# Tidying of shared helpers (the semaphore chain, the default part methods) and of the first-row handling in the pooled-attention normalise and turn steps

A Trainium2 kernel in raw Bass, reviewed for correctness before it was run.

## The reference

~~~python
import numpy as np
import jax
import jax.numpy as jnp
def _softmax(x, axis=-1):
    return jax.nn.softmax(x, axis=axis)
def _gelu(x):
    return jax.nn.gelu(x, approximate=True)
def _silu(x):
    return jax.nn.silu(x)
def _sigmoid(x):
    return jax.nn.sigmoid(x)
def _layernorm(x, axis=-1, eps=1e-05):
    m = jnp.mean(x, axis=axis, keepdims=True)
    v = jnp.var(x, axis=axis, keepdims=True)
    return (x - m) / jnp.sqrt(v + eps)
def _scatter_add(tgt, idx, src, axis=0):
    return tgt.at[idx].add(src)
def _segment_sum(src, seg, n):
    return jax.ops.segment_sum(src, seg, n)
kernel_name = 'mk_seq_postln_d2_jaxref_r4_adf02a'
def setup_inputs(seed: int=0):
    np.random.seed(seed)
    _w = jnp.asarray
    def _L0_attn_setup():
        import jax, jax.numpy as jnp
        import numpy as np
        B, S, D = (2, 1024, 512)
        LN_EPS = 1e-05
        key = jax.random.key(seed)
        ks = jax.random.split(key, 4)
        s = 0.02
        return {'hidden_states': jax.random.normal(ks[0], (B, S, D), jnp.float32), 'attention_mask': jnp.ones((B, S), jnp.int32), 'ln_g': jnp.ones((D,), jnp.float32), 'ln_b': jnp.zeros((D,), jnp.float32), 'Wq': jax.random.normal(ks[1], (D, D), jnp.float32) * s, 'bq': jnp.zeros((D,), jnp.float32), 'Wqa': jnp.zeros((D, D), jnp.float32), 'bqa': jnp.ones((D,), jnp.float32), 'Wk': jax.random.normal(ks[2], (D, D), jnp.float32) * s, 'bk': jnp.zeros((D,), jnp.float32), 'Wka': jnp.zeros((D, D), jnp.float32), 'bka': jnp.ones((D,), jnp.float32), 'Wv': jax.random.normal(ks[3], (D, D), jnp.float32) * s, 'bv': jnp.zeros((D,), jnp.float32)}
    _L0_attn_in = _L0_attn_setup()
    def _L0_ffn_setup():
        import jax, jax.numpy as jnp
        import numpy as np
        ZERO_POINT = 128.0
        def _dequant(wq, scale):
            return (wq.astype(jnp.float32) - ZERO_POINT) * scale[:, None]
        key = jax.random.key(seed)
        ks = jax.random.split(key, 7)
        H, I = (512, 2048)
        B, S = (2, 512)
        hidden_state = jax.random.normal(ks[0], (B, S, H), dtype=jnp.float32)
        gate_w = jax.random.randint(ks[1], (I, H), 0, 64, dtype=jnp.int32)
        up_w = jax.random.randint(ks[2], (I, H), 0, 64, dtype=jnp.int32)
        down_w = jax.random.randint(ks[3], (H, I), 0, 64, dtype=jnp.int32)
        gate_scale = jax.random.uniform(ks[4], (I,), dtype=jnp.float32) * 0.02
        up_scale = jax.random.uniform(ks[5], (I,), dtype=jnp.float32) * 0.02
        down_scale = jax.random.uniform(ks[6], (H,), dtype=jnp.float32) * 0.02
        return {'hidden_state': hidden_state, 'gate_w': gate_w, 'gate_scale': gate_scale, 'up_w': up_w, 'up_scale': up_scale, 'down_w': down_w, 'down_scale': down_scale}
    _L0_ffn_in = _L0_ffn_setup()
    def _L1_attn_setup():
        import jax, jax.numpy as jnp
        import numpy as np
        B, S, HID = (2, 512, 512)
        H, D, K = (16, 128, 4)
        ROPE_BASE = 1000000.0
        EPS_NORM = 1e-06
        def _silu(u):
            return u * jax.nn.sigmoid(u)
        def _causal_dwconv(x_bsc, w_ck):
            C, Kw = w_ck.shape
            y = jax.lax.conv_general_dilated(x_bsc.transpose(0, 2, 1), w_ck[:, None, :], (1,), [(Kw - 1, 0)], dimension_numbers=('NCH', 'OIH', 'NCH'), feature_group_count=C)
            return y.transpose(0, 2, 1)
        def _lag(u, s):
            if s == 0:
                return u
            pad = [(0, 0), (s, 0)] + [(0, 0)] * (u.ndim - 2)
            return jnp.pad(u, pad)[:, :u.shape[1]]
        key = jax.random.key(seed)
        ks = jax.random.split(key, 12)
        p = lambda k, shape: jax.random.normal(k, shape, jnp.float32) * 0.02
        x = jax.random.normal(ks[0], (B, S, HID), jnp.float32)
        return {'x': x, 'Wq': p(ks[1], (HID, H * D)), 'Wk': p(ks[2], (HID, H * D)), 'Wv': p(ks[3], (HID, H * D)), 'Wz': p(ks[4], (HID, H * D)), 'Wa': p(ks[5], (HID, H)), 'Wb': p(ks[6], (HID, H)), 'conv_q_w': p(ks[7], (H * D, K)), 'conv_k_w': p(ks[8], (H * D, K)), 'conv_v_w': p(ks[9], (H * D, K)), 'norm_w': jnp.ones((H * D,), jnp.float32), 'Wout': p(ks[10], (H * D, HID))}
    _L1_attn_in = _L1_attn_setup()
    def _L1_ffn_setup():
        import jax, jax.numpy as jnp
        import numpy as np
        GOLDEN_CENTER = 1.0 / np.e
        GOLDEN_LOWER = 0.5 - np.log(4.0 / 3.0)
        GOLDEN_UPPER = 0.5
        def _golden_weights(x, Wr, temperature):
            inh = jax.nn.sigmoid(x @ Wr / temperature)
            in_zone = (inh >= GOLDEN_LOWER) & (inh <= GOLDEN_UPPER)
            distance = jnp.abs(inh - GOLDEN_CENTER)
            weights = jnp.exp(-distance / 0.1) * in_zone.astype(x.dtype)
            wsum = jnp.sum(weights, axis=-1, keepdims=True)
            no_expert = wsum < 1e-08
            fb = jnp.exp(-distance / 0.3)
            _, top2 = jax.lax.top_k(fb, 2)
            fb_mask = jnp.sum(jax.nn.one_hot(top2, weights.shape[-1], dtype=x.dtype), axis=-2)
            fb_w = fb * fb_mask
            fb_w = fb_w / jnp.maximum(jnp.sum(fb_w, axis=-1, keepdims=True), 1e-08)
            weights = jnp.where(no_expert, fb_w, weights)
            weights = weights / jnp.maximum(jnp.sum(weights, axis=-1, keepdims=True), 1e-08)
            return weights
        key = jax.random.key(seed)
        ks = jax.random.split(key, 5)
        B, T, D, E, F = (2, 512, 512, 8, 512)
        s_in = 1.0 / np.sqrt(D)
        s_f = 1.0 / np.sqrt(F)
        return {'x': jax.random.normal(ks[0], (B, T, D), dtype=jnp.float32), 'Wg': jax.random.normal(ks[1], (E, D, F), dtype=jnp.float32) * s_in, 'Wu': jax.random.normal(ks[2], (E, D, F), dtype=jnp.float32) * s_in, 'Wd': jax.random.normal(ks[3], (E, F, D), dtype=jnp.float32) * s_f, 'Wr': jax.random.normal(ks[4], (D, E), dtype=jnp.float32) * s_in, 'temperature': jnp.ones((1,), dtype=jnp.float32)}
    _L1_ffn_in = _L1_ffn_setup()
    _d = {'L0_attn_hidden_states': _L0_attn_in['hidden_states'], 'L0_attn_attention_mask': _L0_attn_in['attention_mask'], 'L0_attn_ln_g': _L0_attn_in['ln_g'], 'L0_attn_ln_b': _L0_attn_in['ln_b'], 'L0_attn_Wq': _L0_attn_in['Wq'], 'L0_attn_bq': _L0_attn_in['bq'], 'L0_attn_Wqa': _L0_attn_in['Wqa'], 'L0_attn_bqa': _L0_attn_in['bqa'], 'L0_attn_Wk': _L0_attn_in['Wk'], 'L0_attn_bk': _L0_attn_in['bk'], 'L0_attn_Wka': _L0_attn_in['Wka'], 'L0_attn_bka': _L0_attn_in['bka'], 'L0_attn_Wv': _L0_attn_in['Wv'], 'L0_attn_bv': _L0_attn_in['bv'], 'L0_ffn_gate_w': _L0_ffn_in['gate_w'], 'L0_ffn_gate_scale': _L0_ffn_in['gate_scale'], 'L0_ffn_up_w': _L0_ffn_in['up_w'], 'L0_ffn_up_scale': _L0_ffn_in['up_scale'], 'L0_ffn_down_w': _L0_ffn_in['down_w'], 'L0_ffn_down_scale': _L0_ffn_in['down_scale'], 'L1_attn_Wq': _L1_attn_in['Wq'], 'L1_attn_Wk': _L1_attn_in['Wk'], 'L1_attn_Wv': _L1_attn_in['Wv'], 'L1_attn_Wz': _L1_attn_in['Wz'], 'L1_attn_Wa': _L1_attn_in['Wa'], 'L1_attn_Wb': _L1_attn_in['Wb'], 'L1_attn_conv_q_w': _L1_attn_in['conv_q_w'], 'L1_attn_conv_k_w': _L1_attn_in['conv_k_w'], 'L1_attn_conv_v_w': _L1_attn_in['conv_v_w'], 'L1_attn_norm_w': _L1_attn_in['norm_w'], 'L1_attn_Wout': _L1_attn_in['Wout'], 'L1_ffn_Wg': _L1_ffn_in['Wg'], 'L1_ffn_Wu': _L1_ffn_in['Wu'], 'L1_ffn_Wd': _L1_ffn_in['Wd'], 'L1_ffn_Wr': _L1_ffn_in['Wr'], 'L1_ffn_temperature': _L1_ffn_in['temperature']}
    _x0 = _d['L0_attn_hidden_states']
    _d['L0_attn_hidden_states'] = jax.random.normal(jax.random.fold_in(jax.random.key(seed), 1), (4, 512, 512), dtype=_x0.dtype)
    del _x0
    return _d
def reference(L0_attn_hidden_states, L0_attn_attention_mask, L0_attn_ln_g, L0_attn_ln_b, L0_attn_Wq, L0_attn_bq, L0_attn_Wqa, L0_attn_bqa, L0_attn_Wk, L0_attn_bk, L0_attn_Wka, L0_attn_bka, L0_attn_Wv, L0_attn_bv, L0_ffn_gate_w, L0_ffn_gate_scale, L0_ffn_up_w, L0_ffn_up_scale, L0_ffn_down_w, L0_ffn_down_scale, L1_attn_Wq, L1_attn_Wk, L1_attn_Wv, L1_attn_Wz, L1_attn_Wa, L1_attn_Wb, L1_attn_conv_q_w, L1_attn_conv_k_w, L1_attn_conv_v_w, L1_attn_norm_w, L1_attn_Wout, L1_ffn_Wg, L1_ffn_Wu, L1_ffn_Wd, L1_ffn_Wr, L1_ffn_temperature):
    def _L0_attn_ref(hidden_states, attention_mask, ln_g, ln_b, Wq, bq, Wqa, bqa, Wk, bk, Wka, bka, Wv, bv):
        import jax, jax.numpy as jnp
        import numpy as np
        B, S, D = (2, 1024, 512)
        LN_EPS = 1e-05
        mu = jnp.mean(hidden_states, axis=-1, keepdims=True)
        var = jnp.var(hidden_states, axis=-1, keepdims=True)
        h = (hidden_states - mu) * jax.lax.rsqrt(var + LN_EPS) * ln_g + ln_b
        lin = lambda x, W, b: x @ W.T + b
        scale = 1.0 / jnp.sqrt(jnp.float32(D))
        query = lin(h, Wq, bq)
        keys = lin(h, Wk, bk)
        values = lin(h, Wv, bv)
        qw = jnp.exp(lin(query, Wqa, bqa) * scale)
        qw = qw / jnp.cumsum(qw, axis=1)
        pooled_query = jnp.cumsum(qw * query, axis=1)
        mixed_keys = pooled_query * keys
        kw = jnp.exp(lin(mixed_keys, Wka, bka) * scale)
        kw = kw / jnp.cumsum(kw, axis=1)
        pooled_keys = jnp.cumsum(kw * mixed_keys, axis=1)
        return pooled_keys * values
    def _L0_ffn_ref(hidden_state, gate_w, gate_scale, up_w, up_scale, down_w, down_scale):
        import jax, jax.numpy as jnp
        import numpy as np
        ZERO_POINT = 128.0
        def _dequant(wq, scale):
            return (wq.astype(jnp.float32) - ZERO_POINT) * scale[:, None]
        Wg = _dequant(gate_w, gate_scale)
        Wu = _dequant(up_w, up_scale)
        Wd = _dequant(down_w, down_scale)
        g = jnp.einsum('bsh,ih->bsi', hidden_state, Wg)
        u = jnp.einsum('bsh,ih->bsi', hidden_state, Wu)
        h = jax.nn.silu(g) * u
        return jnp.einsum('bsi,hi->bsh', h, Wd)
    def _L1_attn_ref(x, Wq, Wk, Wv, Wz, Wa, Wb, conv_q_w, conv_k_w, conv_v_w, norm_w, Wout):
        import jax, jax.numpy as jnp
        import numpy as np
        B, S, HID = (2, 512, 512)
        H, D, K = (16, 128, 4)
        ROPE_BASE = 1000000.0
        EPS_NORM = 1e-06
        def _silu(u):
            return u * jax.nn.sigmoid(u)
        def _causal_dwconv(x_bsc, w_ck):
            C, Kw = w_ck.shape
            y = jax.lax.conv_general_dilated(x_bsc.transpose(0, 2, 1), w_ck[:, None, :], (1,), [(Kw - 1, 0)], dimension_numbers=('NCH', 'OIH', 'NCH'), feature_group_count=C)
            return y.transpose(0, 2, 1)
        def _lag(u, s):
            if s == 0:
                return u
            pad = [(0, 0), (s, 0)] + [(0, 0)] * (u.ndim - 2)
            return jnp.pad(u, pad)[:, :u.shape[1]]
        Bc, Sc, _ = x.shape
        q = _silu(x @ Wq)
        k = _silu(x @ Wk)
        v = _silu(x @ Wv)
        z = x @ Wz
        a = x @ Wa
        b = x @ Wb
        q = _causal_dwconv(q, conv_q_w)
        k = _causal_dwconv(k, conv_k_w)
        v = _causal_dwconv(v, conv_v_w)
        q = q.reshape(Bc, Sc, H, D)
        k = k.reshape(Bc, Sc, H, D)
        v = v.reshape(Bc, Sc, H, D)
        inv = 1.0 / ROPE_BASE ** (jnp.arange(0, D, 2, dtype=jnp.float32) / D)
        fr = jnp.arange(Sc, dtype=jnp.float32)[:, None] * inv[None, :]
        cos = jnp.concatenate([jnp.cos(fr), jnp.cos(fr)], -1)[None, :, None, :]
        sin = jnp.concatenate([jnp.sin(fr), jnp.sin(fr)], -1)[None, :, None, :]
        def rot_half(u):
            u1, u2 = jnp.split(u, 2, axis=-1)
            return jnp.concatenate([-u2, u1], axis=-1)
        q = q * cos + rot_half(q) * sin
        k = k * cos + rot_half(k) * sin
        q = q / jnp.maximum(jnp.linalg.norm(q, axis=-1, keepdims=True), 1e-12)
        k = k / jnp.maximum(jnp.linalg.norm(k, axis=-1, keepdims=True), 1e-12)
        scale = 1.0 / D ** 0.5
        out = jnp.zeros_like(v)
        for s in range(K):
            k_s = _lag(k, s)
            v_s = _lag(v, s)
            a_s = _lag(a, s)
            attn = jnp.einsum('bshd,bshd->bsh', q, k_s) * scale
            gate = jax.nn.sigmoid(a_s * b)
            out = out + (attn * gate)[..., None] * v_s
        out = out.reshape(Bc, Sc, H * D)
        rms = jax.lax.rsqrt(jnp.mean(out * out, axis=-1, keepdims=True) + EPS_NORM)
        out = out * rms * norm_w * _silu(z)
        return out @ Wout
    def _L1_ffn_ref(x, Wg, Wu, Wd, Wr, temperature):
        import jax, jax.numpy as jnp
        import numpy as np
        GOLDEN_CENTER = 1.0 / np.e
        GOLDEN_LOWER = 0.5 - np.log(4.0 / 3.0)
        GOLDEN_UPPER = 0.5
        def _golden_weights(x, Wr, temperature):
            inh = jax.nn.sigmoid(x @ Wr / temperature)
            in_zone = (inh >= GOLDEN_LOWER) & (inh <= GOLDEN_UPPER)
            distance = jnp.abs(inh - GOLDEN_CENTER)
            weights = jnp.exp(-distance / 0.1) * in_zone.astype(x.dtype)
            wsum = jnp.sum(weights, axis=-1, keepdims=True)
            no_expert = wsum < 1e-08
            fb = jnp.exp(-distance / 0.3)
            _, top2 = jax.lax.top_k(fb, 2)
            fb_mask = jnp.sum(jax.nn.one_hot(top2, weights.shape[-1], dtype=x.dtype), axis=-2)
            fb_w = fb * fb_mask
            fb_w = fb_w / jnp.maximum(jnp.sum(fb_w, axis=-1, keepdims=True), 1e-08)
            weights = jnp.where(no_expert, fb_w, weights)
            weights = weights / jnp.maximum(jnp.sum(weights, axis=-1, keepdims=True), 1e-08)
            return weights
        weights = _golden_weights(x, Wr, temperature)
        gate = jnp.einsum('btd,edf->betf', x, Wg)
        up = jnp.einsum('btd,edf->betf', x, Wu)
        h = jax.nn.silu(gate) * up
        e_out = jnp.einsum('betf,efd->betd', h, Wd)
        out = jnp.einsum('bte,betd->btd', weights, e_out)
        return out
    x = L0_attn_hidden_states
    x = _layernorm(x + _L0_attn_ref(x, L0_attn_attention_mask, L0_attn_ln_g, L0_attn_ln_b, L0_attn_Wq, L0_attn_bq, L0_attn_Wqa, L0_attn_bqa, L0_attn_Wk, L0_attn_bk, L0_attn_Wka, L0_attn_bka, L0_attn_Wv, L0_attn_bv), axis=-1)
    x = _layernorm(x + _L0_ffn_ref(x, L0_ffn_gate_w, L0_ffn_gate_scale, L0_ffn_up_w, L0_ffn_up_scale, L0_ffn_down_w, L0_ffn_down_scale), axis=-1)
    x = _layernorm(x + _L1_attn_ref(x, L1_attn_Wq, L1_attn_Wk, L1_attn_Wv, L1_attn_Wz, L1_attn_Wa, L1_attn_Wb, L1_attn_conv_q_w, L1_attn_conv_k_w, L1_attn_conv_v_w, L1_attn_norm_w, L1_attn_Wout), axis=-1)
    x = _layernorm(x + _L1_ffn_ref(x, L1_ffn_Wg, L1_ffn_Wu, L1_ffn_Wd, L1_ffn_Wr, L1_ffn_temperature), axis=-1)
    return x
_drawn_inputs = setup_inputs
def setup_inputs(seed=0):
    import zlib
    import numpy as np
    out = dict(_drawn_inputs(seed))
    spreads = {'L0_attn_ln_g': (1.0, 0.2),
     'L0_attn_ln_b': (0.0, 0.1),
     'L0_attn_bq': (0.0, 0.1),
     'L0_attn_Wqa': (0.0, 0.312),
     'L0_attn_bqa': (1.0, 0.6),
     'L0_attn_bk': (0.0, 0.1),
     'L0_attn_Wka': (0.0, 0.295),
     'L0_attn_bka': (1.0, 0.6),
     'L0_attn_bv': (0.0, 0.1),
     'L1_attn_norm_w': (1.0, 0.6)}
    factors = {'L1_attn_Wa': 7.663, 'L1_attn_Wb': 8.0}
    for name, (base, spread) in spreads.items():
        noise = np.random.default_rng([zlib.crc32(name.encode()), seed]).standard_normal(out[name].shape)
        drawn = base * np.exp(spread * noise) if base else spread * noise
        out[name] = jnp.asarray(drawn.astype(out[name].dtype))
    for name, factor in factors.items():
        out[name] = (out[name] * factor).astype(out[name].dtype)
    return out
~~~

## The kernel before

This version passed the check below.

Parts that the change does not touch are left out, as marked.

~~~python
import math
from contextlib import ExitStack, contextmanager
import numpy as np
import concourse.bass as bass
from concourse import mybir
F32 = mybir.dt.float32
F32R = mybir.dt.float32r
I32 = mybir.dt.int32
ALU = mybir.AluOpType
ACT = mybir.ActivationFunctionType
AX = mybir.AxisListType
P = 128
BATCH, SEQ, HID = 4, 512, 512
TOK = BATCH * SEQ
KC = HID // P
NTT = TOK // P
TPB = SEQ // P
HEADS, HDIM, LAGS = 16, 128, 4
INNER = 2048
EXPERTS, EXPERT_WIDTH = 8, 512
UNIT = 256
FPU = UNIT // P
LN_EPS = 1e-5
RMS_EPS = 1e-6
ROPE_BASE = 1000000.0
def f32(ap):
    return ap.bitcast(F32)
def product(pe, out, left, right, first=True, last=True):
    n = len(left)
    for k in range(n):
        (lh, ll), (rh, rl) = left[k], right[k]
        pe.matmul(out, lh, rh, start=first and k == 0, stop=False)
        pe.matmul(out, lh, rl, start=False, stop=False)
        done = pe.matmul(out, ll, rh, start=False, stop=last and k == n - 1)
    return done
class Sems:
    def __init__(self, nc, prefix):
        self.nc, self.prefix = nc, prefix
    def __call__(self, name):
        return self.nc.alloc_semaphore(name=f"{self.prefix}_{name}")
@contextmanager
def phase(nc):
    with nc.cleanup_on_exit(), ExitStack() as ctx:
        yield ctx
def wait_apart(eng, sem, value):
    eng.wait_ge(sem, value)
    if not isinstance(value, int):
        eng.nop(nofuse=True)
class Chain:
    def __init__(self, eng, sem, base=0, apart=False):
        self.eng, self.sem, self.n, self.base, self.apart = eng, sem, 0, base, apart
    def link(self, ins):
        ins.then_inc(self.sem, 1)
        self.n += 1
        (wait_apart if self.apart else type(self.eng).wait_ge)(self.eng, self.sem, self.base + self.n)
class Part:
    def early(self, sp):
        pass
    early_scalar = sync = scalar = vector = gpsimd = tensor = early
class Norm(Part):
    def __init__(self, nc, ctx, name, mem, rows=None, banks=None, normalise=True, rms=None, store=None,
                 then=None):
        sem = Sems(nc, name)
        self.mem, self.normalise, self.turn, self.rms, self.store = mem, normalise, banks is not None, rms, store
        self.rows, self.then = rows, then
        self.turned = banks and [b.rearrange("p (k n) -> p k n", n=P) for b in banks]
        small = lambda what, shape: ctx.enter_context(nc.sbuf_tensor(f"{name}_{what}", shape, F32))
        self.stats, self.mv = small("stats", [P, TPB, 6]), small("mv", [P, TPB, 2])
        self.std, self.rstd = small("std", [P, TPB]), small("rstd", [P, TPB])
        if rms:
            self.ms = small("ms", [P, NTT])
            self.saved, self.res, self.ssum = rms
            self.s_ms = sem("ms")
            self.s_root = sem("root")
            self.s_res = sem("res")
            self.s_sum = sem("sum")
        self.s_stat = sem("stat")
        self.s_aggr = sem("aggr")
        self.s_var = sem("var")
        self.s_std = sem("std")
        self.s_row = sem("row")
        self.s_xn = sem("xn")
        self.s_turn = sem("turn")
        self.s_hi = sem("hi")
        self.s_lo = sem("lo")
# ... lines 86 to 88 left out
    def load(self, sp, g):
        for t in range(TPB):
            sp.dma_start(self.res[t], self.saved[:, bass.ds((g * TPB + t) * HID, HID)]).then_inc(self.s_res, 16)
    def early(self, sp):
        if self.rms:
            self.load(sp, 0)
    def sync(self, sp):
        if self.rms:
            with sp.Fori(1, BATCH) as g:
                wait_apart(sp, self.s_sum, g * TPB)
                self.load(sp, g)
        if self.store is not None:
            with sp.Fori(0, BATCH) as g:
                wait_apart(sp, self.s_row, g * TPB + TPB)
# ... lines 103 to 123 left out
    def put(self, dve, g, t):
        if self.normalise:
            self.normalised(dve, g, t, self.rows[t]).then_inc(self.s_xn, 1)
        else:
            dve.tensor_copy(self.rows[t], self.row(g, t)).then_inc(self.s_xn, 1)
    def vector(self, dve):
        dve.sem_inc(self.s_lo, TPB)
        if self.rms:
# ... lines 132 to 164 left out
    def root(self, pool, g):
        wait_apart(pool, self.s_var, g + 1)
        pool.tensor_tensor(self.rstd[:, :], self.std[:, :], self.mem["minus_half"][:, 0:TPB],
                           ALU.pow).then_inc(self.s_std, 1)
    def gpsimd(self, pool, between):
        half = self.mem["minus_half"]
        if self.rms:
# ... lines 172 to 180 left out
    def scalar(self, act, between=None):
        if self.turn:
            for g in range(BATCH):
                if between and g == 1:
# ... lines 185 to 193 left out
            if self.then:
                self.then.scalar_row(act, BATCH - 1)
    def tensor(self, pe):
        if self.turn:
            for g in range(BATCH):
                for t in range(TPB):
# ... lines 200 to 216 left out
def gated_units(nc, name, mem, w_gate, w_up, w_down, units, before, name_after, scales=None, expert_weight=None,
                store=None):
    x_tok, xT_hi, xT_lo = mem["x_tok"], mem["xT_hi"], mem["xT_lo"]
    quantised = scales is not None
    with phase(nc) as ctx:
        sem = Sems(nc, name)
        def sb(what, shape, dt=F32):
            return ctx.enter_context(nc.sbuf_tensor(f"{name}_{what}", shape, dt))
        def bank(what):
            return ctx.enter_context(nc.psum_tensor(f"{name}_{what}", [P, 512], F32))
        W = KC * UNIT
        raw = [[sb(f"raw{p}{m}", [P, W], I32 if quantised else F32) for m in range(3)] for p in range(2)]
        w_hi = [[sb(f"whi{p}{m}", [P, W], F32R) for m in range(3)] for p in range(2)]
        w_lo = [[sb(f"wlo{p}{m}", [P, W], F32R) for m in range(3)] for p in range(2)]
# ... lines 231 to 234 left out
        if quantised:
# ... lines 236 to 238 left out
            flat = [[raw[p][m][:, :].bitcast(F32) for m in range(3)] for p in range(2)]
        else:
            flat = [[raw[p][m][:, :] for m in range(3)] for p in range(2)]
        G = [bank(f"G{r}") for r in range(2)]
        U = [bank(f"U{r}") for r in range(2)]
        D = [bank(f"D{r}") for r in range(TPB)]
# ... lines 245 to 263 left out
        NB = 2
        CH = FPU * BATCH
        def rotated(eng, before, body):
            before()
            with eng.Fori(0, units // 2 - 1) as i:
                body(i, False)
            body(units // 2 - 1, True)
        def weight_split_hi(act, pair, u, p):
            for m in range(3):
# ... lines 273 to 277 left out
        with nc.Block() as block:
            @block.sync
            def _(sp):
                if quantised:
                    for t, src in ((scale_gate, scales[0]), (scale_up, scales[1]), (scale_down, scales[2])):
                        sp.dma_start(t[:, :], src).then_inc(s_const, 16)
                def load(u, p):
                    for m, w in enumerate((w_gate, w_up, w_down)):
                        src = w[u, :, :] if isinstance(u, int) else w[bass.ds(u, 1), :, :].rearrange("a p n -> (a p) n")
                        sp.dma_start(raw[p][m][:, :], src).then_inc(s_raw[p], 16)
                for part in ahead:
                    part.early(sp)
                load(0, 0)
                for part in ahead:
                    part.sync(sp)
                sp.wait_ge(s_ahead, 1)
                load(1, 1)
                with sp.Fori(1, units // 2) as i:
                    for p in range(2):
                        wait_apart(sp, s_wlo, (2 * i + (p - 1)) * 3)
                        load(2 * i + p, p)
                after.sync(sp)
            @block.tensor
            def _(pe):
# ... lines 302 to 373 left out
            def _(pool):
# ... lines 375 to 381 left out
                def body(i, last):
                    for p in range(2):
                        for t in range(BATCH):
                            for f in range(FPU):
                                r = (2 * i + p) * CH + (t * FPU + f)
                                pool.wait_ge(s_hhi, r + 1)
                                pool.tensor_tensor(in_lo[t % 2][:, f, :], inner[f][:, :],
                                                   f32(in_hi[t % 2][:, f, :]), ALU.subtract).then_inc(s_hlo, 1)
                            if t == 1 and not (last and p):
                                weight_split_lo(2 * i + p + 1, 1 - p)
                            if last and p and t:
# ... lines 393 to 395 left out
                rotated(pool, lambda: None, body)
            @block.vector
            def _(dve):
                dve.sem_inc(s_h, NB)
# ... lines 400 to 410 left out
                def inner_chunks(u, t, p):
                    for f in range(FPU):
# ... lines 413 to 416 left out
                        if quantised:
                            ins = dve.scalar_tensor_tensor(inner[f][:, :], U[f][:, :],
                                                           scale_up[:, bass.ds(u * FPU + f, 1)], gated[f][:, :],
                                                           op0=ALU.mult, op1=ALU.mult)
                        else:
                            ins = dve.tensor_tensor(inner[f][:, :], U[f][:, :], gated[f][:, :], ALU.mult)
                        ins.then_inc(s_h, 1)
                def add(u, t, p, e):
                    for tt in range(TPB):
# ... lines 426 to 430 left out
                        if expert_weight is None:
                            ins = dve.tensor_tensor(row, D[tt][:, :], row, ALU.add)
                        else:
                            ins = dve.scalar_tensor_tensor(row, D[tt][:, :],
                                                           expert_weight[:, bass.ds(e + j * EXPERTS, 1)], row,
                                                           op0=ALU.mult, op1=ALU.add)
                        ins.then_inc(s_acc, 1)
                for part in ahead:
                    part.vector(dve)
                if quantised:
                    dve.wait_ge(s_const, 48)
# ... lines 442 to 445 left out
                def body(i, last):
                    steps = [(2 * i + p, t, p) for p in range(2) for t in range(BATCH)]
                    for n, (u, t, p) in enumerate(steps):
                        if n + 1 < len(steps):
                            inner_chunks(*steps[n + 1])
                        elif not last:
                            inner_chunks(2 * i + 2, 0, 0)
                        if quantised and t == 0 and not (last and p):
                            dequantise(i + p, 1 - p)
                        if last and p and t:
# ... lines 456 to 459 left out
                rotated(dve, lambda: inner_chunks(0, 0, 0), body)
def until(eng, sem, value):
    if not isinstance(value, int) or value > 0:
        eng.wait_ge(sem, value)
def pooled_attention(nc, mem, x, w, biases):
    x_tok, ident = mem["x_tok"], mem["ident"]
    NAMES = ("q", "qa", "k", "ka", "v")
    SCALE = 1.0 / math.sqrt(HID)
    with phase(nc) as ctx:
        sem = Sems(nc, "pool")
        def sb(what, shape, dt=F32):
            return ctx.enter_context(nc.sbuf_tensor(f"pool_{what}", shape, dt))
# ... lines 472 to 487 left out
        banks = [ctx.enter_context(nc.psum_tensor(f"pool_bank{j}", [P, SEQ], F32)) for j in range(4)]
        turned = [ctx.enter_context(nc.psum_tensor(f"pool_turned{j}", [P, TPB, P], F32)) for j in range(2)]
        back = [ctx.enter_context(nc.psum_tensor(f"pool_back{j}", [P, HID], F32)) for j in range(2)]
        G_, B_, BQ, BQA, BK, BKA, BV = (lambda k, n=n: col[:, n * KC + k:n * KC + k + 1] for n in range(7))
        staging = {"q": qf, "k": kf, "qa": mixed, "v": vf, "ka": res}
        ORDER = ("q", "k", "qa", "v", "ka")
# ... lines 494 to 519 left out
        ROW = 4 * KC
        FRONT, SLOT = 3 * KC, 5 * KC
        def place(kind, b, m):
            if isinstance(b, int) and b == 0 and kind in ("q", "k", "qa"):
                return ("q", "k", "qa").index(kind) * KC + m
            if isinstance(b, int) and b == BATCH - 1 and kind == "ka":
                return FRONT + b * SLOT + KC + m
            own = b if kind in ("v", "ka") else b - 1
            return FRONT + own * SLOT + ("v", "q", "ka", "k", "qa").index(kind) * KC + m
        def step(b, m, n):
            return b * ROW + (m // 2 * 8 + n * 2 + m % 2)
        def in_slots(eng, prologue, slot):
            prologue()
            slot(0, 1)
            with eng.Fori(1, BATCH - 1) as i:
                slot(i, i + 1)
            slot(BATCH - 1, None)
        def later(b):
            return not isinstance(b, int) or b > 0
        with nc.Block() as block:
            @block.sync
            def _(sp):
                view = x_tok[:, :].rearrange("p (j n) -> p j n", n=HID)
# ... lines 543 to 554 left out
                for b in range(1, BATCH):
                    row(b)
            @block.tensor
            def _(pe):
                def weights_ready(n):
                    at = ORDER.index(n)
                    pe.wait_ge(s_wlo_p if at % 2 else s_wlo_d, at // 2 + 1)
                def chunks(kind, b, rh, rl):
                    for m in range(KC):
                        at = place(kind, b, m)
                        until(pe, s_ev, at - 3)
                        product(pe, banks[m][:, :],
                                [(w_hi[kind][:, k, m * P:(m + 1) * P], w_lo[kind][:, k, m * P:(m + 1) * P])
                                 for k in range(KC)],
                                [(rh[:, k, :], rl[:, k, :]) for k in range(KC)]).then_inc(s_mm, 1)
                def turn(b):
                    pe.wait_ge(s_n1, b * N1 + N1)
                    for k in range(KC):
# ... lines 573 to 582 left out
                def prologue():
                    turn(0)
                    weights_ready("q")
                    queries(0)
# ... lines 587 to 600 left out
                def slot(b, nxt):
                    chunks("v", b, h_hi, h_lo)
                    if nxt is not None:
                        turn(nxt)
                        queries(nxt)
                    if later(b):
                        turn_back(b - 1)
                    pe.wait_ge(s_mlo, b * KC + KC)
                    chunks("ka", b, m_hi, m_lo)
                    if nxt is not None:
                        chunks("k", nxt, h_hi, h_lo)
                        query_weights(nxt)
                in_slots(pe, prologue, slot)
                turn_back(BATCH - 1)
            @block.scalar
            def _(act):
                act.wait_ge(s_col, 16)
                for n, c in ((0, 3), (1, 5)):
                    act.activation(scaled[:, n * KC:(n + 1) * KC], col[:, c * KC:(c + 1) * KC], ACT.Copy,
                                   scale=SCALE).then_inc(s_scaled, 1)
                act.wait_ge(s_scaled, 2)
                def split_hi(n):
                    act.wait_ge(s_raw[n], 16)
                    act.activation(w_hi[n][:, :, :], staging[n][:, :, :], ACT.Copy).then_inc(s_whi, 1)
                def bank(kind, b, m):
                    act.wait_ge(s_mm, place(kind, b, m) + 1)
                    return banks[m][:, :]
                def turn(b, first=False):
                    for k in range(KC):
                        act.wait_ge(s_t, b * KC + (k + 1))
                        until(act, s_hlo, b * KC + (k - 1))
                        act.activation(hf[k % 2][:, :], turned[k % 2][:, :, :].rearrange("p a b -> p (a b)"),
                                       ACT.Identity, bias=B_(k), scale=G_(k)).then_inc(s_hf, 1)
                        act.wait_ge(s_hf, b * KC + (k + 1))
                        if not first:
                            act.wait_ge(s_mm, place("v", b - 1, KC - 1) + 1)
                        act.activation(h_hi[:, k, :], hf[k % 2][:, :], ACT.Copy).then_inc(s_hhi, 1)
                def queries(b):
                    for m in range(KC):
                        src = bank("q", b, m)
                        until(act, s_gain["qa"], b * KC)
                        act.activation(qf[:, m, :], src, ACT.Identity, bias=BQ(m)).then_inc(s_ev, 1)
                def split_queries(b):
                    for m in range(KC):
                        act.wait_ge(s_ev, place("q", b, m) + 1)
                        if later(b):
                            act.wait_ge(s_mm, place("ka", b - 1, KC - 1) + 1)
                        act.activation(m_hi[:, m, :], qf[:, m, :], ACT.Copy).then_inc(s_qhi, 1)
                def keys(b):
                    for m in range(KC):
                        src = bank("k", b, m)
                        until(act, s_out["qa"], b * KC)
                        act.activation(kf[:, m, :], src, ACT.Identity, bias=BK(m)).then_inc(s_ev, 1)
                def exponentials(kind, b, column, other, rows_of_other):
                    for m in range(KC):
                        src = bank(kind, b, m)
                        if later(rows_of_other):
                            act.wait_ge(s_out[other], (rows_of_other - 1) * KC + (m + 1))
                        act.activation(expw[m][:, :], src, ACT.Exp, bias=scaled[:, column + m:column + m + 1],
                                       scale=SCALE).then_inc(s_ev, 1)
                def split_mixed(b):
                    for m in range(KC):
                        act.wait_ge(s_out["qa"], b * KC + (m + 1))
                        act.wait_ge(s_mm, place("qa", b, KC - 1) + 1)
                        act.activation(m_hi[:, m, :], mixed[:, m, :], ACT.Copy).then_inc(s_mhi, 1)
                def prologue():
                    split_hi("q")
                    turn(0, True)
                    split_hi("k")
                    queries(0)
                    split_queries(0)
                    split_hi("qa")
                    keys(0)
                    split_hi("v")
                    split_hi("ka")
                    exponentials("qa", 0, 0, "ka", 0)
                def slot(b, nxt):
                    for m in range(KC):
                        src = bank("v", b, m)
                        until(act, s_out["ka"], b * KC)
                        act.activation(vf[:, m, :], src, ACT.Identity, bias=BV(m)).then_inc(s_ev, 1)
                    if nxt is not None:
                        turn(nxt)
                        queries(nxt)
                    split_mixed(b)
                    exponentials("ka", b, KC, "qa", b + 1)
                    if nxt is not None:
                        split_queries(nxt)
                        keys(nxt)
                        exponentials("qa", nxt, 0, "ka", nxt)
                in_slots(act, prologue, slot)
            @block.gpsimd
            def _(pool):
                def weight_lo(at):
# ... lines 695 to 722 left out
                def slot(b, nxt):
                    if nxt is not None:
                        root(nxt, s_n1, N1, var, rstd, s_r1)
                    gain("qa", b, 0, qf)
                    if nxt is not None:
                        split_h(nxt)
                    result("qa", b, 0, kf, mixed)
                    gain("qa", b, 1, qf)
                    result("qa", b, 1, kf, mixed)
                    split_lo(s_mhi, s_mlo, m_hi, m_lo, lambda m: mixed[:, m, :], b)
                    if later(b):
                        root(b - 1, s_n2, N2, var2, rstd2, s_r2)
                    gain("ka", b, 0, mixed)
                    if nxt is not None:
                        split_lo(s_qhi, s_qlo, m_hi, m_lo, lambda m: qf[:, m, :], nxt)
                    until(pool, s_b, b * TPB)
                    result("ka", b, 0, vf, res)
                    gain("ka", b, 1, mixed)
                    result("ka", b, 1, vf, res)
                in_slots(pool, prologue, slot)
                root(BATCH - 1, s_n2, N2, var2, rstd2, s_r2)
            @block.vector
            def _(dve):
                dve.sem_inc(s_add, 2)
                def row(b, t):
                    return x_tok[:, (b * TPB + t) * HID:(b * TPB + t + 1) * HID] if isinstance(b, int) else \
                        x_tok[:, bass.ds(b * (TPB * HID) + t * HID, HID)]
                def weight_lo(at):
                    n = ORDER[at]
                    dve.wait_ge(s_whi, at + 1)
                    dve.tensor_tensor(w_lo[n][:, :, :], staging[n][:, :, :], f32(w_hi[n][:, :, :]),
                                      ALU.subtract).then_inc(s_wlo_d, 1)
                def first_norm(b, first=False):
                    wait_apart(dve, s_x, b * 16 + 16)
                    at = b * N1
                    for t in range(TPB):
                        dve.bn_stats(stats[:, t, :], row(b, t)).then_inc(s_n1, 1)
                    for t in range(TPB):
                        wait_apart(dve, s_n1, at + (t + 1))
                        dve.bn_aggr(mv[:, t, :], stats[:, t, :]).then_inc(s_n1, 1)
                    for t in range(TPB):
                        dve.wait_ge(s_n1, at + (TPB + t + 1))
                        dve.tensor_scalar(var[:, t:t + 1], mv[:, t, 1:2], LN_EPS, None, ALU.add).then_inc(s_n1, 1)
                    dve.wait_ge(s_r1, b + 1)
                    if not first:
                        dve.wait_ge(s_t, b * KC)
                    for t in range(TPB):
                        dve.tensor_scalar(xn[:, t, :], row(b, t), mv[:, t, 0:1], rstd[:, t:t + 1],
                                          ALU.subtract, ALU.mult).then_inc(s_n1, 1)
                def pooling(kind, b, out):
                    every = ones[:, :].to_broadcast([P, SEQ])
                    done = s_step[kind]
                    def own(m, n):
                        dve.wait_ge(done, step(b, m, n) + 1)
                    for pair in range(KC // 2):
                        both = [(m, expw[m][:, :], out[:, m, :]) for m in (2 * pair, 2 * pair + 1)]
                        for m, e, c in both:
                            dve.wait_ge(s_ev, place(kind, b, m) + 1)
                            dve.tensor_tensor_scan(c, every, e, 0.0, ALU.mult, ALU.add).then_inc(done, 1)
                        for m, e, c in both:
                            own(m, 0)
                            dve.reciprocal(c, c).then_inc(done, 1)
                        for m, e, c in both:
                            own(m, 1)
                            dve.wait_ge(s_gain[kind], b * KC + (m + 1))
                            dve.tensor_tensor(c, e, c, ALU.mult).then_inc(done, 1)
                        for m, e, c in both:
                            own(m, 2)
                            dve.tensor_tensor_scan(e, every, c, 0.0, ALU.mult, ALU.add).then_inc(done, 1)
                def second_norm(b):
                    at = b * N2
                    for t in range(TPB):
                        dve.wait_ge(s_b, b * TPB + (t + 1))
                        dve.tensor_tensor(row(b, t), row(b, t), back[t % 2][:, :], ALU.add).then_inc(s_add, 1)
                        wait_apart(dve, s_add, b * TPB + (t + 3))
                        dve.bn_stats(stats2[:, t, :], row(b, t)).then_inc(s_n2, 1)
                    for t in range(TPB):
                        wait_apart(dve, s_n2, at + (t + 1))
                        dve.bn_aggr(mv2[:, t, :], stats2[:, t, :]).then_inc(s_n2, 1)
                    for t in range(TPB):
                        dve.wait_ge(s_n2, at + (TPB + t + 1))
                        dve.tensor_scalar(var2[:, t:t + 1], mv2[:, t, 1:2], LN_EPS, None, ALU.add).then_inc(s_n2, 1)
                    dve.wait_ge(s_r2, b + 1)
                    for t in range(TPB):
                        dve.tensor_scalar(row(b, t), row(b, t), mv2[:, t, 0:1], rstd2[:, t:t + 1],
                                          ALU.subtract, ALU.mult).then_inc(s_n2, 1)
                def prologue():
                    dve.memset(ones[:, :], 1.0).then_inc(s_ones, 1)
                    dve.wait_ge(s_ones, 1)
                    first_norm(0, True)
                    weight_lo(0)
                    weight_lo(2)
                    weight_lo(4)
                def slot(b, nxt):
                    if nxt is not None:
                        first_norm(nxt)
                    pooling("qa", b, mixed)
                    if later(b):
                        second_norm(b - 1)
                    pooling("ka", b, res)
                in_slots(dve, prologue, slot)
                second_norm(BATCH - 1)
class Projection(Part):
    def __init__(self, nc, ctx, name, mem, w, n, by_token, n_tok, parts, plain, banks, by_feature=None):
        sem = Sems(nc, name)
        self.mem, self.w, self.n, self.n_tok = mem, w, n, n_tok
        self.by_token, self.by_feature = by_token, by_feature
        (self.w_hi, self.w_lo), (self.w_f, self.rows) = parts, plain
        self.prod, self.turned = banks
        self.s_w, self.s_hi, self.s_lo = sem("w"), sem("hi"), sem("lo")
        self.s_p = sem("p")
# ... lines 834 to 836 left out
        self.s_out = sem("out")
    def early(self, sp):
        sp.dma_start(self.w_f, self.w).then_inc(self.s_w, 16)
    def early_scalar(self, act):
        act.wait_ge(self.s_w, 16)
        act.activation(self.w_hi, self.w_f, ACT.Copy).then_inc(self.s_hi, 1)
    def split(self, pool):
        pool.wait_ge(self.s_hi, 1)
        pool.tensor_tensor(self.w_lo, self.w_f, f32(self.w_hi), ALU.subtract).then_inc(self.s_lo, 1)
    def sync(self, sp):
        if self.by_feature is not None:
            with sp.Fori(0, BATCH) as b:
                wait_apart(sp, self.s_r, b + 1)
                sp.dma_start(self.by_feature[:, bass.ds(b * SEQ, SEQ)], self.rows[0:self.n, :]).then_inc(self.s_out, 16)
            sp.wait_ge(self.s_out, 16 * BATCH)
    def product_row(self, pe, b):
        xT_hi, xT_lo = self.mem["xT_hi"], self.mem["xT_lo"]
        cols = slice(b * SEQ, (b + 1) * SEQ)
        if b:
            pe.wait_ge(self.s_r, b)
        else:
            pe.wait_ge(self.s_lo, 1)
        product(pe, self.prod, [(self.w_hi[:, k * P:(k + 1) * P], self.w_lo[:, k * P:(k + 1) * P]) for k in range(KC)],
                [(xT_hi[:, k, cols], xT_lo[:, k, cols]) for k in range(KC)]).then_inc(self.s_p, 1)
    def scalar_row(self, act, b):
        act.wait_ge(self.s_p, b + 1)
        if b:
            act.wait_ge(self.s_t, b)
            if self.by_feature is not None:
                act.wait_ge(self.s_out, 16 * b)
        act.activation(self.rows, self.prod, ACT.Copy).then_inc(self.s_r, 1)
    def turn_row(self, pe, b):
        pe.wait_ge(self.s_r, b + 1)
        for t in range(TPB):
            at = (b * TPB + t) * self.n_tok
            last = pe.matmul(self.turned[:, at:at + self.n_tok], self.rows[:, t * P:(t + 1) * P],
                             self.mem["ident"][:, 0:self.n_tok], start=True, stop=True)
        last.then_inc(self.s_t, 1)
    def vector(self, dve):
        dve.wait_ge(self.s_t, BATCH)
        dve.tensor_copy(self.by_token, self.turned[:, 0:NTT * self.n_tok]).then_inc(self.s_c, 1)
        dve.wait_ge(self.s_c, 1)
        if self.by_feature is not None:
            dve.wait_ge(self.s_out, 16 * BATCH)
    def tensor(self, pe):
        pe.wait_ge(self.s_c, 1)
def lagged_attention(nc, mem, w_heads, w_out, conv, norm_w, tables, band, lag_a, lag_b, saved, before):
    x_tok, xT_hi, xT_lo, ident = mem["x_tok"], mem["xT_hi"], mem["xT_lo"], mem["ident"]
    PAD = LAGS - 1
    BAND = P + PAD
    STEPS = HEADS * BATCH
    CONV = LAGS
    SPLIT_AT = {1: (0, 1), 2: (2, 3), 3: (4,)}
    with phase(nc) as ctx:
        sem = Sems(nc, "lag")
        def sb(what, shape, dt=F32):
            return ctx.enter_context(nc.sbuf_tensor(f"lag_{what}", shape, dt))
        def bank(what, shape=(P, SEQ)):
            return ctx.enter_context(nc.psum_tensor(f"lag_{what}", list(shape), F32))
# ... lines 896 to 920 left out
        A, B = bank("A"), bank("B")
        scores = bank("scores", (P, TPB, 256))
        NORM_AT = 160
        VT, O = bank("VT"), bank("O")
        OP = [bank(f"OP{j}") for j in range(2)]
# ... lines 926 to 953 left out
        s_acc = sem("acc")
        def slots(eng, task):
            def slot(i, c):
                steps = []
                for lag in range(4):
                    ok = not isinstance(i, int) or 0 <= 8 * i + c - lag < STEPS
                    steps.append(Step(i, c - lag) if ok else None)
                task(*steps)
            for c in range(3):
                slot(0, c)
            with eng.Fori(0, STEPS // 8 - 1) as i:
                for c in range(3, 11):
                    slot(i, c)
            for c in range(3, 11):
                slot(STEPS // 8 - 1, c)
        class Step:
            def __init__(self, i, c):
                if not isinstance(i, int):
                    self.s, self.head = i * 8 + c, i * 2 + c // BATCH
                else:
                    self.s, self.head = 8 * i + c, 2 * i + c // BATCH
                self.b, self.buf, self.wbuf = c % BATCH, c % 2, (c // BATCH) % 2
                self.known = isinstance(i, int)
            def past(self, eng, sem_, per=1, back=1):
                until(eng, sem_, (self.s - (back - 1)) * per)
            def past_apart(self, eng, sem_):
                self.past(eng, sem_)
                if not self.known:
                    eng.nop(nofuse=True)
            def now(self, eng, sem_, per=1, part=None):
                eng.wait_ge(sem_, self.s * per + (per if part is None else part))
        def next_head(st):
            return not st.known or st.head + 1 < HEADS
        def at(t, col):
            return t[:, bass.ds(col, 1)]
        with nc.Block() as block:
            @block.sync
            def _(sp):
                def load(head):
                    one = slice(head, head + 1) if isinstance(head, int) else bass.ds(head, 1)
                    sp.dma_start(raw[:, :, :, :].rearrange("p a k n -> p (a k n)"),
                                 w_heads[one, :, :].rearrange("a p n -> (a p) n")).then_inc(s_raw, 16)
                    sp.dma_start(raw_out[:, :], w_out[one, :, :].rearrange("a p n -> (a p) n")).then_inc(s_raw, 16)
                for part in ahead:
                    part.early(sp)
                load(0)
                for t, src in ((cos_sin[:, :, :].rearrange("p a n -> p (a n)"), tables), (band_t[:, :], band),
# ... lines 1001 to 1003 left out
                for part in ahead:
                    part.sync(sp)
                def task(f, l1, l2, l3):
                    if f:
# ... lines 1008 to 1011 left out
                        row = f.head + HEADS
                        src = lag_b[slice(row, row + 1) if isinstance(row, int) else bass.ds(row, 1),
                                    f.b * SEQ:(f.b + 1) * SEQ]
                        sp.dma_start(b_row[:, 0:SEQ], src.to_broadcast([P, SEQ])).then_inc(s_b, 16)
                        for n, c in enumerate((cq, ck)):
                            f.now(sp, s_cqk, 8, 7 + n)
                            if not f.known:
                                sp.nop(nofuse=True)
                            f.past(sp, s_rot, 4)
                            for half in range(2):
                                to, of = half * 64, 64 - half * 64
                                sp.dma_start(swapped[n][to:to + 64, :], c[of:of + 64, :]).then_inc(s_swap[n], 16)
                slots(sp, task)
            @block.tensor
            def _(pe):
                def projection(st, n, out, done):
# ... lines 1028 to 1290 left out
class Route(Part):
    CENTER, LOWER, UPPER = 1.0 / math.e, 0.5 - math.log(4.0 / 3.0), 0.5
    def __init__(self, nc, ctx, logits, temperature, number):
        sem = Sems(nc, "route")
        def small(what, shape):
            return ctx.enter_context(nc.sbuf_tensor(f"route_{what}", shape, F32))[:, :]
# ... lines 1297 to 1305 left out
        self.temperature, self.number = temperature, number
    def early(self, sp):
        sp.dma_start(self.num, self.number).then_inc(self.s_in, 16)
        sp.dma_start(self.temp, self.temperature.rearrange("(a n) -> a n", a=1).to_broadcast([P, 1])).then_inc(self.s_in, 16)
# ... lines 1310 to 1317 left out
    def vector(self, dve):
# ... lines 1319 to 1321 left out
        CENTER, LOWER, UPPER, E = self.CENTER, self.LOWER, self.UPPER, EXPERTS
# ... lines 1323 to 1361 left out
def program(nc, a, out):
    lag_b = nc.dram_tensor("lag_b_scratch", [2 * HEADS, TOK], F32, kind="Internal").ap()
    saved = nc.dram_tensor("residual_scratch", [P, NTT * HID], F32, kind="Internal").ap()
    with ExitStack() as ctx:
        mem = {}
        for name, shape in (("x_tok", [P, NTT * HID]), ("ident", [P, P]), ("minus_half", [P, NTT])):
            mem[name] = ctx.enter_context(nc.sbuf_tensor(name, shape, F32))
        s_id = ctx.enter_context(nc.semaphore("s_ident"))
# ... lines 1370 to 1378 left out
        for name in ("xT_hi", "xT_lo"):
            mem[name] = ctx.enter_context(nc.sbuf_tensor(name, [P, KC, TOK], F32R))
# ... lines 1381 to 1385 left out
        with nc.sbuf_tensor("lag_a", [P, NTT * HEADS], F32) as lag_a, nc.sbuf_tensor("ssum", [P, NTT * HEADS], F32) as ssum:
# ... lines 1387 to 1393 left out
            with nc.sbuf_tensor("expert_weight", [P, NTT * EXPERTS], F32) as expert_weight:
# ... lines 1395 to 1404 left out
def kernel(**inputs):
# ... lines 1406 to 1456 left out
    for name, t in arrays.items():
        host["in_" + name] = np.ascontiguousarray(t)
        dram[name] = nc.dram_tensor("in_" + name, t.shape, mybir.dt.from_np(t.dtype), kind="ExternalInput").ap()
    out = nc.dram_tensor("out", (TOK, HID), F32, kind="ExternalOutput").ap()
# ... lines 1461 to 1464 left out
~~~

## The change

The edit removes options and flags that the program is not meant to need. `Chain` becomes a plain counter that always waits on the value it has just produced, and `Part` no longer offers a default `gpsimd` method. In pooled attention, `turn` and `first_norm` decide from the row index with `later(b)` whether an earlier row must be waited for, so the caller no longer passes a `first` flag. The instruction stream should stay the same.

~~~diff
--- before.py
+++ after.py
@@ -46,18 +46,18 @@
     eng.wait_ge(sem, value)
     if not isinstance(value, int):
         eng.nop(nofuse=True)
 class Chain:
-    def __init__(self, eng, sem, base=0, apart=False):
-        self.eng, self.sem, self.n, self.base, self.apart = eng, sem, 0, base, apart
+    def __init__(self, eng, sem):
+        self.eng, self.sem, self.n = eng, sem, 0
     def link(self, ins):
         ins.then_inc(self.sem, 1)
         self.n += 1
-        (wait_apart if self.apart else type(self.eng).wait_ge)(self.eng, self.sem, self.base + self.n)
+        self.eng.wait_ge(self.sem, self.n)
 class Part:
     def early(self, sp):
         pass
-    early_scalar = sync = scalar = vector = gpsimd = tensor = early
+    early_scalar = sync = scalar = vector = tensor = early
 class Norm(Part):
     def __init__(self, nc, ctx, name, mem, rows=None, banks=None, normalise=True, rms=None, store=None,
                  then=None):
         sem = Sems(nc, name)
@@ -624,16 +624,16 @@
                     act.activation(w_hi[n][:, :, :], staging[n][:, :, :], ACT.Copy).then_inc(s_whi, 1)
                 def bank(kind, b, m):
                     act.wait_ge(s_mm, place(kind, b, m) + 1)
                     return banks[m][:, :]
-                def turn(b, first=False):
+                def turn(b):
                     for k in range(KC):
                         act.wait_ge(s_t, b * KC + (k + 1))
                         until(act, s_hlo, b * KC + (k - 1))
                         act.activation(hf[k % 2][:, :], turned[k % 2][:, :, :].rearrange("p a b -> p (a b)"),
                                        ACT.Identity, bias=B_(k), scale=G_(k)).then_inc(s_hf, 1)
                         act.wait_ge(s_hf, b * KC + (k + 1))
-                        if not first:
+                        if later(b):
                             act.wait_ge(s_mm, place("v", b - 1, KC - 1) + 1)
                         act.activation(h_hi[:, k, :], hf[k % 2][:, :], ACT.Copy).then_inc(s_hhi, 1)
                 def queries(b):
                     for m in range(KC):
@@ -664,9 +664,9 @@
                         act.wait_ge(s_mm, place("qa", b, KC - 1) + 1)
                         act.activation(m_hi[:, m, :], mixed[:, m, :], ACT.Copy).then_inc(s_mhi, 1)
                 def prologue():
                     split_hi("q")
-                    turn(0, True)
+                    turn(0)
                     split_hi("k")
                     queries(0)
                     split_queries(0)
                     split_hi("qa")
@@ -751,9 +751,9 @@
                     n = ORDER[at]
                     dve.wait_ge(s_whi, at + 1)
                     dve.tensor_tensor(w_lo[n][:, :, :], staging[n][:, :, :], f32(w_hi[n][:, :, :]),
                                       ALU.subtract).then_inc(s_wlo_d, 1)
-                def first_norm(b, first=False):
+                def first_norm(b):
                     wait_apart(dve, s_x, b * 16 + 16)
                     at = b * N1
                     for t in range(TPB):
                         dve.bn_stats(stats[:, t, :], row(b, t)).then_inc(s_n1, 1)
@@ -763,9 +763,9 @@
                     for t in range(TPB):
                         dve.wait_ge(s_n1, at + (TPB + t + 1))
                         dve.tensor_scalar(var[:, t:t + 1], mv[:, t, 1:2], LN_EPS, None, ALU.add).then_inc(s_n1, 1)
                     dve.wait_ge(s_r1, b + 1)
-                    if not first:
+                    if later(b):
                         dve.wait_ge(s_t, b * KC)
                     for t in range(TPB):
                         dve.tensor_scalar(xn[:, t, :], row(b, t), mv[:, t, 0:1], rstd[:, t:t + 1],
                                           ALU.subtract, ALU.mult).then_inc(s_n1, 1)
@@ -808,9 +808,9 @@
                                           ALU.subtract, ALU.mult).then_inc(s_n2, 1)
                 def prologue():
                     dve.memset(ones[:, :], 1.0).then_inc(s_ones, 1)
                     dve.wait_ge(s_ones, 1)
-                    first_norm(0, True)
+                    first_norm(0)
                     weight_lo(0)
                     weight_lo(2)
                     weight_lo(4)
                 def slot(b, nxt):
~~~

## The check

The check is the build for the chip, then a run in the instruction-level simulator with its race detector on. The run must end, and the outputs must be finite and agree with the reference within bounds. The ways it can end:

A. it passes
B. a data race: two accesses to the same memory (SBUF, PSUM or DRAM) that nothing orders, a PSUM bank conflict among them
C. a semaphore race: a wait that different increments can meet, or an increment or clear that is not ordered with a wait and can change what the wait sees
D. deadlock or hang: instructions wait on each other for ever, whether the build finds the cycle, the simulator stops, or the run times out
E. NaN or inf turns up in an output or on the way
F. wrong values: finite, but they differ from the reference by more than the check allows
G. a read of memory that was never written or still holds another tile's data, or an access out of bounds
H. the build refuses the kernel: no space, an operand or instruction that the hardware rules do not allow, or a check of the builder such as low-precision accumulation
I. the chip stops the program with an error

## The review, before the run

The change adds no buffer, bank, semaphore or instruction. The question is whether any emitted wait differs, and whether any call site relied on something now removed.

**ScalarE `turn(b)`.** The guard on `act.wait_ge(s_mm, place("v", b - 1, KC - 1) + 1)` was `not first` and is now `later(b)`. It protects `h_hi`, which TensorE reads for the `v` products of the previous row.
- `prologue` calls `turn(0)`. `later(0)` is False, so no wait is emitted, as with `turn(0, True)`.
- `slot(0, 1)` calls `turn(1)`. `later(1)` is True. `place("v", 0, 3)` is FRONT + 3 = 15, so the wait is for 16. TensorE has then issued q, k and qa (12) and v (4), which makes exactly 16.
- `eng.Fori(1, BATCH - 1)` calls `turn(i + 1)` with a non-int, so `later` is True and the wait stays.
- `slot(BATCH - 1, None)` makes no call.

If the wait had been emitted for row 0, `place("v", -1, 3)` would be 12 - 20 + 3 = -5, a wait for -4. The guard avoids this just as the flag did.

**VectorE `first_norm(b)`.** The guarded wait `dve.wait_ge(s_t, b * KC)` keeps `xn` from being overwritten before TensorE has turned the previous row. Row 0 skips it, row 1 waits for 4 and looped rows wait for `b * KC`. The four increments on row 0's transposes supply the 4. The trips are the same and the waits are the same.

**Scope of `later`.** It is defined in `pooled_attention` beside `in_slots`, before `with nc.Block()`. `split_queries` and the VectorE `slot` already use it, with int and loop values. No shown engine body shadows it. Both signatures lost `first`, and both prologue calls that passed `True` were edited.

**`Chain.link`.** With `base=0, apart=False` the old expression was `type(self.eng).wait_ge(self.eng, self.sem, 0 + self.n)`. The new one is the same method bound to the instance with the same integer. The increment still precedes the wait. The Trainium skill's VectorE page says a same-engine read-after-write needs a semaphore, and that protection remains for every chained instruction.

The risk is a call in the omitted lines that still passes `base` or `apart`, which would raise TypeError during the build. The loops that can be read count on their own: `first_norm` and `second_norm` use `at = b * N1` and `at = b * N2` with `wait_apart`, and `pooling` uses `step(b, m, n)`. `Norm` has its own `s_stat`, `s_aggr` and `s_var`. The likely user is `Route.vector`, a straight-line calculation that needs neither option. This cannot be closed from the visible text.

**`Part.gpsimd`.** Removing the default matters only if some part without its own method is called. `Norm` defines `gpsimd(self, pool, between)` with a required second argument, while the old default `early(self, sp)` accepted only one. No uniform loop over `ahead` could therefore have served both: one argument fails on `Norm`, two fail on the default. `Projection` gives its GpSimd work through `split(pool)`. The loops over `early`, `sync` and `vector` keep their defaults, and so do `early_scalar`, `scalar` and `tensor`. A separate call on a non-`Norm` part in omitted code would raise AttributeError while building, which is unlikely.

**Everything else.** PSUM bank rotation, `s_ev` and `s_mm` numbering, DMA counts, dtypes, split-precision products and SBUF allocation are untouched. Race ordering and numerics follow the version that passed.

The place that deserves the least trust is `Chain.__init__`, because its callers lie in omitted lines. A miss there or in `Part` would stop the build, not change values.

Chances: A 95%, B 0.5%, C 0.5%, D 0.7%, E 0.2%, F 0.5%, G 0.3%, H 2.1%, I 0.2%.

Forecast: A

## The result

The version passed the check.

## Which parts matter

Each of these was run through the same check:

- the change without its part at lines 50 to 51 (from `def __init__(self, eng, sem, base=0, apart=False):`) of the kernel before: passed the check
- the change without its part at lines 628 to 628 (from `def turn(b, first=False):`) of the kernel before: passed the check

## Why

The edit holds because each wait it rewrites comes out the same for every row, and because nothing the build runs uses what was removed.

**`h_hi` on ScalarE.** `turn(b)` overwrites `h_hi`, which TensorE reads for row `b - 1`. The last of those reads is `chunks("v", b, h_hi, h_lo)` in that row's own slot, since a row's `q` and `k` products come before its `v` products. The order is asked for by `act.wait_ge(s_mm, place("v", b - 1, KC - 1) + 1)`, now under `if later(b):`. ScalarE's `slot` has already waited for the same count, through `bank("v", b, m)` with the last `m`, before it calls `turn(nxt)`.
- Row 0: `later(0)` is False and no wait is emitted, as with `first=True`.
- Row 1: the wait is for 12 + 3 + 1 = 16. TensorE has by then done 12 products in the prologue and 4 for `v`.
- Rows 2 and 3, from `eng.Fori(1, BATCH - 1)`: `later` is True for a loop value. For row 2 the wait is 12 + 20 + 3 + 1 = 36. The count agrees: 16, then 4 each for `q`, `ka`, `k`, `qa` and the next `v`.

Two slips can be weighed (not run). Without any guard, row 0 would wait for -4, because `place("v", -1, 3)` is 12 - 20 + 3 = -5. With a guard that skipped row 1, the write of `h_hi` would still come after row 0's `v` products: `slot(0, 1)` has waited for `s_mm` to reach 16 before it calls `turn(1)`, and `turn` itself waits on `s_t` for transposes that TensorE issues after those products. In the code as printed this guarded wait repeats an order that already holds.

**`xn` on VectorE.** `dve.wait_ge(s_t, b * KC)` keeps `first_norm` from overwriting `xn` before TensorE has turned the previous row. It is skipped for row 0, is 4 for row 1 and `b * KC` in the loop, as before. Here a needless wait on row 0 would be for 0. A guard that left out a later row would leave the order to other waits, such as those on `s_whi` in `weight_lo` for row 1 and on `s_ev` in `pooling` for the rows after it, which ScalarE raises after its own waits on `s_t` (not run).

**`Chain`.** With `base` 0 the old code waited for `0 + self.n` and the new code waits for `self.n`, after the same `then_inc`. The lost `apart` option would have changed nothing at base 0. `wait_apart` adds its `nop` only when the value is not an int, and `self.n` is one.

The real risk was a call that still passed `base` or `apart`, which would raise TypeError. The whole change built and passed, so no such call is made. The run that kept `def __init__(self, eng, sem, base=0, apart=False):` with the new `link` also passed, which fits. A chain created once and linked inside a hardware loop, with its semaphore not reset in each trip, would need a base that grows per trip, or its waits would already be met on the second trip (not run).

**`Part`.** Removing the default `gpsimd` would give an AttributeError if a part without its own method were asked for it. The build executes these calls, and it passed. `early`, `sync`, `scalar`, `vector`, `tensor` and `early_scalar` keep their default.

**What the runs do not settle.** The run that kept `def turn(b, first=False):` leaves a parameter that the new body ignores, so it shows only that the signature is free to change. Neither run removes the `later(b)` guards, so what row 0 would do without them is reasoned, not observed. That the waits are the same rests on the counting, and the pass agrees with it.

## On a chip

No chip run is shown. The edit leaves the waits as they were, so what stays open is what was open for the kernel before, for example the accuracy of the `ACT.Exp` results: the Trainium skill's "ScalarE: Activation LUTs" page reports up to 165 units in the last place of error measured for that function. Whether the simulator models that error is not shown.

## The review in hindsight

The forecast was right. The deciding step was the count for `turn`: no wait for row 0, 16 for row 1, and a guard that stays True for loop values, together with the note that an unguarded row 0 would wait for -4. The same check on `s_t` closed `first_norm`.

The review rightly placed the leftover risk in callers of `Chain` and named its form, a TypeError at build. It could have added that at base 0 `apart` had no effect on the emitted code, because `wait_apart` adds its `nop` only for a value that is not an int. A leftover call that passed `apart` would still raise TypeError, so the risk at build is the same for both options.

One step leaned on an assumption: "No uniform loop over `ahead` could therefore have served both". That rules out a loop that uses the default only if a `Norm` is in the list being looped over, which was assumed. The conclusion stands by the passing run.

## What to carry to other kernels

When a flag such as `first` gives way to a test on the index, evaluate the test for every kind of index the code passes: literal 0, a literal above 0, and a hardware loop value. Then put numbers into each guarded wait and compare them with the increments made by that point. When an option or a default method is removed from a helper, check every call, since a leftover use stops the build; where a counter is kept in Python, check too whether any use sits inside a hardware loop that needs a base.
